# A change to a kernel

A Trainium2 kernel in raw Bass. Each change is traced through the code before it is run; then its result is given, and at the end why.

## The inputs

From the reference program:

~~~python
kernel_name = 'mk_audio_tower_d1_tok_audfeat2048_r4_778e33'
~~~

The reference program's inputs, by name, type and shape:

~~~text
x: float32 [64, 125, 64]
L0_tok_W: float32 [1024, 512]
L0_tok_b: float32 [512]
L0_tok_g1: float32 [1024]
L0_tok_b1: float32 [1024]
L0_tok_g2: float32 [512]
L0_tok_b2: float32 [512]
L0_attn_w_gate: float32 [2816, 512]
L0_attn_g_gate: float32 [512]
L0_attn_w_down: float32 [512, 1408]
L0_attn_g_down: float32 [1408]
L0_ffn_router_w: float32 [32, 512]
L0_ffn_w_gate: float32 [32, 512, 192]
L0_ffn_w_up: float32 [32, 512, 192]
L0_ffn_w_down: float32 [32, 192, 512]
~~~

## The kernel

This version passes the check below. Parts that the changes do not touch are left out, as marked.

~~~python
import concourse.bass as bass
from concourse import mybir
from contextlib import ExitStack
F32 = mybir.dt.float32
F32R = mybir.dt.float32r
BF16 = mybir.dt.bfloat16
F16 = mybir.dt.float16
I32 = mybir.dt.int32
ALU = mybir.AluOpType
ACT = mybir.ActivationFunctionType
AX = mybir.AxisListType
NB, NPATCH, TIN, FEAT = 64, 7, 16, 64
TOK = NB * NPATCH
NG, G = 4, TOK // 4
KIN = TIN * FEAT
KC = KIN // 128
D = 512
DC = D // 128
I1 = 1408
IC = I1 // 128
NE, TOPK, IE = 32, 8, 192
P = 128
# ... lines 23 to 37 stand in the diff
    eng.wait_ge(sem, value)
class Step:
    def __init__(self, k, u, first=False, last=False):
        self.k, self.u, self.first, self.last = k, u, first, last
    def upto(self, d):
        return U * self.k + (self.u + d + 1)
    def tile(self, d):
        return U * self.k + (self.u + d)
    def slot(self, d, n):
        return (self.u + d) % n
    def landed(self, d, each=16):
        return each * self.k + each * ((self.u + d) // U + 1)
    def added(self, d):
        return 16 * (U // 2) * self.k + 16 * ((self.u + d) // 2 + 1)
    def early(self, d):
        return isinstance(self.k, int) and self.u + d < 0
    def beyond(self, d):
        return self.last and self.u + d >= U
def steps_from(eng, more_i, more_ready):
# ... lines 57 to 70 stand in the diff
        def sb(name, shape, dt):
            return ctx.enter_context(nc.sbuf_tensor(name, shape, dt))
        def sem(name):
            return ctx.enter_context(nc.semaphore(name))
        big = sb("big", [128, 22 * D], F32)
        w_in_raw = big[:, :].rearrange("p (b d) -> p b d", b=22)
        vec_row = big[0:1, 0:4 * D]
        at = [0]
        def late(cols, dt=F32):
# ... lines 80 to 89 stand in the diff
        spare = [0]
        def after(cols):
            spare[0] += cols
            assert spare[0] <= DC * I1
# ... lines 94 to 117 stand in the diff
        h = sb("h", [G, NG, D], F32)
        h_work = sb("h_work", [G, 2, D], F32)
        q1_t = sb("q1_t", [128, DC, TOK], BF16)
        bias_bc = sb("bias_bc", [G, D], F32)
# ... lines 122 to 124 left out
        gdn_bc = sb("gdn_bc", [G, I1], F32)
# ... lines 126 to 133 left out
        abs_sum = sb("abs_sum", [128, 8 + DC], F32)
        abs_tot = sb("abs_tot", [128, 2], F32)
        zeros = sb("zeros", [128, ROW], F32)
# ... lines 137 to 139 left out
        ident = sb("ident", [128, 128], F32)
        ident16 = sb("ident16", [128, 128], BF16)
        ident_h = sb("ident_h", [128, 128], F16)
# ... lines 143 to 146 left out
        before = sb("before", [G, NG, TOK], BF16)
        rw_t = sb("rw_t", [128, DC, NE], F32)
# ... lines 149 to 166 left out
        iota_e16 = sb("iota_e16", [NE, 1], F16)
        iota_t = sb("iota_t", [NE, NT], F32)
        before_e = sb("before_e", [NE, NE], F32)
        ones16 = sb("ones16", [NE, 128], F16)
        neg16 = sb("neg16", [1, NE], F16)
        rank_pm = sb("rank_pm", [NE, TOK], F32)
        t_a = sb("t_a", [NE, NT], F32)
        t_b = sb("t_b", [NE, NT], F32)
        t_c = sb("t_c", [NE, NT], F32)
        owner = sb("owner", [NE, NT], F16)
        shift = sb("shift", [NE, NT], F16)
# ... lines 178 to 185 stand in the diff
        hit = sb("hit", [128, TOK], F16)
        idx_f = sb("idx_f", [128, 4], F32)
        idx = sb("idx", [128, 4], I32)
# ... lines 189 to 191 left out
        def bank(b, n=1):
            return ps[:, b:b + n, :].rearrange("p b c -> p (b c)")
        def q2t_parts(g):
            b = 6 if g < 3 else 0
            return ((0, 9), bank(b)), ((9, IC), bank(b + 1))
        def q1t_part(g):
            return ps[:, (4, 4, 7, 6)[g], 0:DC * G // 2]
        def z_bank(g):
            return bank(7 if g < 3 else 2)[0:G, :]
        def low_half(t):
            return t.bitcast(F16)[:, 0::2]
# ... lines 203 to 218 stand in the diff
        ld_patch = sem("ld_patch")
# ... lines 220 to 227 stand in the diff
        ld_part1 = [sem(f"ld_part1_{g}") for g in range(NG)]
        dve_chain = sem("dve_chain")
        pool_chain = sem("pool_chain")
        root_ready = sem("root_ready")
        root_done = sem("root_done")
        consts = sem("consts")
# ... lines 234 to 250 left out
        wt_ready = sem("wt_ready")
        wd_ready = sem("wd_ready")
# ... lines 253 to 263 left out
        q2t_done = sem("q2t_done")
# ... lines 265 to 275 left out
        rows_out = sem("rows_out")
        sums_ready = sem("sums_ready")
# ... lines 278 to 292 left out
        idx_ready = sem("idx_ready")
        add_ready = sem("add_ready")
        gu_done = sem("gu_done")
        xt_done = sem("xt_done")
# ... lines 297 to 313 stand in the diff
        DOWN_PART = [0, 3, 6, 9, 11]
        win_v = w_in.rearrange("p (b d) -> p b d", b=22)
        wdown_v = w_down.rearrange("p (c d) -> p c d", c=IC)
# ... lines 317 to 319 left out
        def store(eng, g, done):
            eng.wait_ge(fin_ready, g + 1)
            eng.dma_start(out_v[g * G:(g + 1) * G, :], part[0][:, g, :]).then_inc(done, 16)
        @block.sync
        def _(sp):
            def load_x(g):
                sp.dma_start(xt[:, g, :], x[g * G:(g + 1) * G, :]).then_inc(ld_x[g], 16)
            def load_down_piece(m):
                a, b = DOWN_PART[m], DOWN_PART[m + 1]
                sp.dma_start(w_down_raw[:, a:b, :], wdown_v[:, a:b, :]).then_inc(ld_wdown[m], 16)
            load_x(0)
            for n in range(2):
                sp.dma_start(raw_flat[:, n * 4 * D:(n + 1) * 4 * D],
                             w_tok.rearrange("(p c) n -> p (c n)", c=KC)[:, n * 4 * D:(n + 1) * 4 * D]
# ... lines 334 to 344 left out
            load_in_piece(3)
            for m in range(4):
                load_down_piece(m)
# ... lines 348 to 416 stand in the diff
        @block.gpsimd
        def _(pool):
            chain = [0]
            def link(ins):
                chain[0] += 1
                ins.then_inc(pool_chain, 1)
                pool.wait_ge(pool_chain, chain[0])
            link(nc.gpsimd.memset(ones[:, :], 1.0))
            link(nc.gpsimd.memset(ident[:, :], 0.0))
            link(nc.gpsimd.affine_select(out=ident[:, :], in_=ident[:, :], compare_op=ALU.not_equal, fill=1.0,
                                         base=0, pattern=[[-1, 128]], channel_multiplier=1))
            link(nc.gpsimd.tensor_copy(ident16[:, :], ident[:, :]))
            nc.gpsimd.tensor_copy(ident_h[:, :], ident[:, :])
# ... lines 430 to 434 left out
            nc.gpsimd.memset(zeros[:, :], 0.0).then_inc(consts, 1)
# ... lines 436 to 443 left out
            def affine(g):
# ... lines 445 to 447 left out
                link(nc.gpsimd.tensor_tensor(h[:, g, :], h[:, g, :], g2_bc[:, :], ALU.mult))
                nc.gpsimd.tensor_tensor(h[:, g, :], h[:, g, :], b2_bc[:, :], ALU.add).then_inc(affine_ready, 1)
            def down_gain(g):
# ... lines 451 to 453 left out
                if g >= 2:
                    pool.wait_ge(q2t_done, g - 1)
                nc.gpsimd.tensor_tensor(swg[:, g % 2, :], swi[:, g % 2, :], gdn_bc[:, :], ALU.mult).then_inc(swg_ready, 1)
            root()
            link(nc.gpsimd.memset(before[:, :, :], 1.0))
            nc.gpsimd.affine_select(out=before[:, :, :], in_=before[:, :, :], compare_op=ALU.is_gt, fill=-1.0,
                                    base=0, pattern=[[-G, NG], [1, TOK]], channel_multiplier=-1).then_inc(consts, 1)
            link(nc.gpsimd.memset(before_e[:, :], 1.0))
            nc.gpsimd.affine_select(out=before_e[:, :], in_=before_e[:, :], compare_op=ALU.is_gt, fill=0.0,
                                    base=0, pattern=[[1, NE]], channel_multiplier=-1).then_inc(consts, 1)
# ... lines 464 to 470 stand in the diff
            def levels_down(m):
                if m == 0:
                    pool.wait_ge(tot_read, 2)
                w = w_down_raw[:, DOWN_PART[m]:DOWN_PART[m + 1], :]
                nc.gpsimd.tensor_scalar(w, w, wscale[:, 1:2], MAGIC, ALU.mult, ALU.add).then_inc(pool_level_ready, 1)
# ... lines 476 to 496 left out
            def gather(st, d):
                if st.beyond(d):
                    return
                s = st.slot(d, 4)
                pool.wait_ge(idx_ready, st.upto(d))
# ... lines 502 to 509 stand in the diff
                s, n = st.slot(d, 4), st.slot(d, 2)
                pool.wait_ge(y_ready, st.upto(d))
                pool.wait_ge(add_ready, st.upto(d))
                wait(pool, added[n], st.added(d - 2))
# ... lines 514 to 520 stand in the diff
            for st in steps_from(pool, more_i, more_ready):
                gather(st, 3)
                scatter(st, -1)
            scatter(Step(st.k, U - 1), 0)
        @block.scalar
        def _(act):
            act.dma_start(vec_row, vecs.rearrange("(a n) -> a n", a=1)).then_inc(ld_vec, 16)
            act.dma_start(gb_c[:, :], gb1).then_inc(ld_patch, 16)
            def spread(n):
                act.wait_ge(bc_done, n + 1)
                dst = (bias_bc, g2_bc, b2_bc, gin_bc)[n]
                nc.scalar.activation(dst[:, :], bank(2 + n)[0:G, :], ACT.Copy).then_inc(bc_ready, 1)
            def patch_half(g):
# ... lines 534 to 538 left out
                for c in range(KC // 2):
                    last = nc.scalar.activation(patch_t[g % 2][:, c, :], patch_bank(g, c), ACT.Identity,
                                                scale=gb_c[:, c:c + 1], bias=gb_c[:, KC + c:KC + c + 1])
# ... lines 542 to 555 left out
            def abs_down(m):
# ... lines 557 to 559 left out
                nc.scalar.activation(junk[:, 0:(b - a) * D], w_down_raw[:, a:b, :].rearrange("p c d -> p (c d)"), ACT.Abs,
                                     accum_out=abs_sum[:, 8 + m:9 + m]).then_inc(abs_down_ready, 1)
            def copy_q1t(g):
                act.wait_ge(q1t_done, g + 1)
                nc.scalar.activation(q1_t[:, :, g * G:(g + 1) * G],
                                     q1t_part(g).bitcast(F16).rearrange("p (c t) -> p c t", c=DC),
                                     ACT.Identity, scale=1024.0, bias=unshift[:, 0:1]).then_inc(q1t_ready, 1)
            def sign_in(n):
                act.wait_ge(level_ready, n + 1)
                nc.scalar.activation(w_t4[:, :, 2 * n * 128:(2 * n + 2) * 128].rearrange("p c (b q) -> p b c q", b=2),
                                     w_in_raw[:, 2 * n:2 * n + 2, :].rearrange("p b (c q) -> p b c q", c=DC), ACT.Sign,
                                     bias=neg_magic[:, 0:1]).then_inc(wt_ready, 1)
            def sign_down(m):
                act.wait_ge(pool_level_ready, m + 1)
                a, b = DOWN_PART[m], DOWN_PART[m + 1]
                nc.scalar.activation(wd_t[:, a:b, :], w_down_raw[:, a:b, :], ACT.Sign, bias=neg_magic[:, 0:1]
                                     ).then_inc(wd_ready, 1)
            def silu1(g):
# ... lines 578 to 581 left out
                nc.scalar.activation(swi[:, g % 2, :], bank(0, 3)[0:G, 0:I1], ACT.Silu, scale=deq[:, g:g + 1]
                                     ).then_inc(sig_ready, 1)
            act.wait_ge(consts, 1)
            prepare(0, ACT.Silu)
# ... lines 586 to 614 left out
            def square2(g):
                act.wait_ge(swi_ready, g + 1)
                scrap(ssq2_ready, g + 1)
                nc.scalar.activation(junk[0:G, 0:I1], swi[:, g % 2, :], ACT.Square, accum_out=ssq[:, 4 + g:5 + g]
                                     ).then_inc(ssq2_ready, 1)
            def scale2(g):
                act.wait_ge(fscale_ready, g + 1)
                nc.scalar.activation(swg[:, g % 2, :], swg[:, g % 2, :], ACT.Identity, scale=fscale[:, g:g + 1],
                                     bias=magic[0:G, 0:1]).then_inc(scaled_ready, 1)
            def copy_q2t(g):
                act.wait_ge(q2t_done, g + 1)
                if g:
                    act.wait_ge(q2t_ready, g)
                for (a, b), src in q2t_parts(g):
                    last = nc.scalar.activation(q2_t[:, a:b, g * G:(g + 1) * G],
                                                src[:, 0:(b - a) * G // 2].bitcast(F16).rearrange("p (c t) -> p c t", t=G),
                                                ACT.Identity, scale=1024.0, bias=unshift[:, 0:1])
                last.then_inc(q2t_ready, 1)
            def copy_xrt(g):
# ... lines 634 to 636 left out
                nc.scalar.activation(xr_t[:, g % 2, :, :], bank(3 + g % 2)[:, 0:DC * G].rearrange("p (c t) -> p c t", c=DC),
                                     ACT.Copy).then_inc(xrt_ready, 1)
# ... lines 639 to 663 left out
            nc.scalar.activation(mask_pm[:, :], bank(7)[0:NE, 0:TOK // 2].bitcast(BF16), ACT.Identity, scale=2.0,
                                 bias=minus_one[0:NE, 0:1]).then_inc(flip_ready, 1)
            prepare(2, ACT.Silu)
            def x_turned(st, d):
                if st.beyond(d):
                    return
                act.wait_ge(xt_done, st.upto(d))
                wait(act, gu_done, st.upto(d - 2))
                nc.scalar.activation(x_t[:, st.slot(d, 2), :, :],
                                     bank(2 + st.slot(d, 2)).rearrange("p (c t) -> p c t", c=4), ACT.Copy
                                     ).then_inc(xt_ready, 1)
            def y_out(st, d):
                if st.early(d):
                    return
# ... lines 678 to 689 stand in the diff
            for g in (1, 3):
                store(act, g, act_out_done)
            act.wait_ge(act_out_done, 16 * 2)
        @block.tensor
        def _(pe):
            def transpose_patch(g):
# ... lines 696 to 699 left out
                for c in range(KC):
                    last = nc.tensor.transpose(patch_bank(g, c), xt[:, g, c::KC], ident[0:G, 0:G])
# ... lines 702 to 722 left out
            def transpose_q1(g):
# ... lines 724 to 731 left out
                for c in range(DC):
                    last = nc.tensor.transpose(q1t_part(g)[:, c * G // 2:(c + 1) * G // 2].bitcast(F16),
                                               low_half(h_work[:, g % 2, c * 128:(c + 1) * 128]), ident_h[0:G, 0:G])
                last.then_inc(q1t_done, 1)
            def total(which):
                if which == 0:
                    pe.wait_ge(abs_in_ready, 8)
                else:
                    pe.wait_ge(abs_down_ready, DC)
# ... lines 741 to 757 left out
            def products(g, half_):
                for a in range(0, I1, 512):
                    w = min(512, I1 - a)
                    if g == 0:
                        pe.wait_ge(wt_ready, -(-(half_ * I1 + a + w) // 256))
                    for c in range(DC):
# ... lines 764 to 767 left out
            def transpose_q2(g):
# ... lines 769 to 773 left out
                for (a, b), dst in q2t_parts(g):
                    if a and g in (1, 2):
                        pe.wait_ge(z_read, g)
                    for c in range(a, b):
                        last = nc.tensor.transpose(dst[:, (c - a) * G // 2:(c - a + 1) * G // 2].bitcast(F16),
                                                   low_half(swg[:, g % 2, c * 128:(c + 1) * 128]), ident_h[0:G, 0:G])
                last.then_inc(q2t_done, 1)
            def mlp_out(g, between=None):
                pe.wait_ge(q2t_ready, g + 1)
                if g == 0:
                    pe.wait_ge(wd_ready, DC)
                for c in range(IC):
                    if between is not None and c == IC // 2:
                        transpose_q2(between)
                    last = nc.tensor.matmul(z_bank(g), q2_t[:, c, g * G:(g + 1) * G], wd_t[:, c, :],
                                            start=c == 0, stop=c == IC - 1)
                last.then_inc(z_done, 1)
            def transpose_row(g):
# ... lines 792 to 794 left out
                for c in range(DC):
                    last = nc.tensor.transpose(bank(3 + g % 2)[:, c * G:(c + 1) * G], rows[:, g, c * 128:(c + 1) * 128],
                                               ident[0:G, 0:G])
                last.then_inc(xrt_done, 1)
            def logits_product(g):
# ... lines 800 to 804 left out
                for c in range(DC):
                    last = nc.tensor.matmul(bank(5 + g % 2)[0:G, 0:NE], xr_t[:, g % 2, c, :], rw_t[:, c, :], start=c == 0, stop=c == DC - 1)
                last.then_inc(logit_done, 1)
            pe.wait_ge(consts, 1)
# ... lines 809 to 846 left out
            logits_product(0)
            logits_product(1)
            transpose_row(2)
# ... lines 850 to 856 stand in the diff
                nc.tensor.transpose(bank(7)[0:NE, g * G // 2:(g + 1) * G // 2].bitcast(BF16), mask[:, g, :],
                                    ident16[0:G, 0:G])
                last = nc.tensor.matmul(bank(0)[0:NE, 0:TOK], mask[:, g, :], before[:, g, :], start=False, stop=g == NG - 1)
            last.then_inc(rank_done, 1)
            def place_row(st, d, b=7):
# ... lines 862 to 864 left out
                wait(pe, idx_ready, st.upto(d - 1))
                if isinstance(t, int):
                    pick = ident16[0:NE, t:t + 1]
                else:
                    pick = owner[:, bass.ds(t, 1)]
# ... lines 870 to 882 stand in the diff
                    return
                s = st.slot(d, 4)
# ... lines 885 to 909 stand in the diff
                             ).then_inc(place_done, 1)
            for t in (1, 2):
                nc.tensor.matmul(bank(3 + t)[:, 0:TOK], ident16[0:NE, t:t + 1].broadcast_to([NE, 128]), place[:, :],
# ... lines 913 to 922 left out
            pe.wait_ge(idx_ready, 3)
            pe.wait_ge(table_ready, 1)
            for st in steps_from(pe, more_i, more_ready):
                place_row(st, 3)
# ... lines 927 to 933 stand in the diff
            chain = [0]
            def link(ins):
                chain[0] += 1
                ins.then_inc(dve_chain, 1)
                dve.wait_ge(dve_chain, chain[0])
            def moments(src, n, slot=0):
# ... lines 940 to 942 left out
                link(nc.vector.bn_aggr(mv[:, slot, :], stats[:, 0:n // 512, :].rearrange("p c s -> p (c s)")))
            powers = [0]
            def power(src, scale, eps):
                return get_power(ask_power(src, scale, eps))
            def ask_power(src, scale, eps):
                n = powers[0]
                powers[0] += 1
                nc.vector.tensor_scalar(root_in[:, n:n + 1], src, scale, eps, ALU.mult, ALU.add).then_inc(root_ready, 1)
# ... lines 951 to 954 left out
            def norm_patch(g):
# ... lines 956 to 958 left out
                nc.vector.tensor_scalar(xt[:, g, :], xt[:, g, :], mv[:, 0, 0:1], rstd[:, 0:1], ALU.subtract, ALU.mult
                                        ).then_inc(xhat_ready, 1)
            def patch_half(g):
# ... lines 962 to 966 left out
                for c in range(KC // 2, KC):
                    last = nc.vector.tensor_scalar(patch_t[g % 2][:, c, :], patch_bank(g, c), gb_c[:, c:c + 1],
                                                   gb_c[:, KC + c:KC + c + 1], ALU.mult, ALU.add)
                last.then_inc(patch_dve, 1)
            def quant_scale(which, g, norm):
                n = 4 * which + g
                link(nc.vector.tensor_scalar(amax[:, n:n + 1], amax[:, n:n + 1], norm[:, 0:1], EPS5, ALU.mult, ALU.max))
                link(nc.vector.reciprocal(qscale[:, :], amax[:, n:n + 1]))
                return nc.vector.tensor_scalar(fscale[:, g:g + 1], qscale[:, :], 127.0, norm[:, 0:1], ALU.mult, ALU.mult)
            def token_sum(g):
# ... lines 977 to 979 left out
                nc.vector.tensor_tensor(h[:, g, :], bank(2 + g % 2)[0:G, :], bias_bc[:, :], ALU.add).then_inc(tok_read, 1)
            def token_norm(g):
# ... lines 982 to 984 left out
                nc.vector.tensor_scalar(h[:, g, :], h[:, g, :], mv[:, 0, 0:1], rstd[:, 0:1], ALU.subtract, ALU.mult
                                        ).then_inc(norm_ready, 1)
            def quantise1(g):
# ... lines 988 to 995 left out
                link(nc.vector.scalar_tensor_tensor(work, h[:, g, :], mv[:, 0, 0:1], gin_bc[:, :], ALU.subtract, ALU.mult))
                link(nc.vector.tensor_reduce(amax[:, g:g + 1], work, AX.X, ALU.max, apply_absolute_value=True))
                link(quant_scale(0, g, get_power(n)))
                nc.vector.tensor_scalar(work, work, fscale[:, g:g + 1], QUANT_MAGIC, ALU.mult, ALU.add).then_inc(q1_ready, 1)
            def weight_scale(which, size, nth):
                dve.wait_ge(tot_done, nth)
                w = slice(which, which + 1)
                link(nc.vector.tensor_reduce(abs_tot[:, w], bank(5)[:, ABS_COLS[which]], AX.X, ALU.add))
                link(nc.vector.tensor_scalar(wmean[:, w], abs_tot[:, w], 1.0 / size, EPS5, ALU.mult, ALU.max))
# ... lines 1005 to 1009 left out
            def levels(n):
                w = w_in_raw[:, 2 * n:2 * n + 2, :]
                nc.vector.tensor_scalar(w, w, wscale[:, 0:1], MAGIC, ALU.mult, ALU.add).then_inc(level_ready, 1)
# ... lines 1013 to 1018 left out
            dve.wait_ge(consts, 1)
# ... lines 1020 to 1055 left out
            def factor2(g):
                n = 4 + g
                dve.wait_ge(swg_ready, g + 1)
                link(nc.vector.tensor_reduce(amax[:, n:n + 1], swg[:, g % 2, :], AX.X, ALU.max, apply_absolute_value=True))
                quant_scale(1, g, get_power(norm2[g])).then_inc(fscale_ready, 1)
            def residual(g):
                dve.wait_ge(z_done, g + 1)
                link(nc.vector.tensor_scalar(deq2[:, :], amax[:, 4 + g:5 + g], 1.0 / 127.0, wmean[0:G, 1:2],
                                             ALU.mult, ALU.mult))
                nc.vector.scalar_tensor_tensor(h[:, g, :], z_bank(g), deq2[:, 0:1], h[:, g, :], ALU.mult, ALU.add
# ... lines 1066 to 1070 left out
            def row(g, n):
                nc.vector.tensor_scalar(rows[:, g, 0:D], h[:, g, :], mv[:, g, 0:1], get_power(n), ALU.subtract, ALU.mult
                                        ).then_inc(row_ready, 1)
            def top(g):
# ... lines 1075 to 1079 left out
                nc.vector.tensor_scalar(neg_max[:, g:g + 1], top8[:, 0:1], -1.0, None, ALU.mult).then_inc(max_ready, 1)
# ... lines 1081 to 1105 left out
            def picked_weights():
# ... lines 1107 to 1109 left out
                for g in range(NG):
                    last = nc.vector.scalar_tensor_tensor(picked[:, g, :], expo[:, g, :], esum[:, g:g + 1], mask[:, g, :],
                                                          ALU.mult, ALU.mult, accum_out=psum8[:, g:g + 1])
                link(last)
                link(nc.vector.reciprocal(psum8[:, :], psum8[:, :]))
                for g in range(NG):
                    last = nc.vector.tensor_scalar(rows[:, g, D:ROW], picked[:, g, :], psum8[:, g:g + 1], None, ALU.mult)
# ... lines 1117 to 1119 left out
            rank = bank(0)[0:NE, 0:TOK]
            nc.vector.tensor_scalar(count[:, :], rank[:, 0:1], -1.0, -2.0 * P, ALU.mult, ALU.add).then_inc(count_ready, 1)
            dve.wait_ge(flip_ready, 1)
            link(nc.vector.scalar_tensor_tensor(rank_pm[:, :], rank, float(P), mask_pm[:, :], ALU.add, ALU.mult))
            dve.wait_ge(count_ready, 1)
            nc.vector.scalar_tensor_tensor(place[:, :], rank_pm[:, :], count[:, 0:1], trow[0:NE, :], ALU.add, ALU.add
                                           ).then_inc(place_ready, 1)
            def find(st, d, b=7):
                if st.beyond(d):
                    return
# ... lines 1130 to 1139 stand in the diff
                    dve.wait_ge(added[st.slot(0, 2)], st.added(-4))
                nc.vector.tensor_copy(add_idx[:, s:s + 1], idx[:, s:s + 1]).then_inc(add_ready, 1)
            zero = Step(0, 0)
            find(zero, 0)
            link(nc.vector.tensor_scalar(n_over[:, :], count[:, :], 0.0, None, ALU.is_gt))
            link(nc.vector.scalar_tensor_tensor(n_over[:, :], count[:, :], float(P), n_over[:, :], ALU.is_gt, ALU.add))
            nc.vector.scalar_tensor_tensor(n_over[:, :], count[:, :], 2.0 * P, n_over[:, :], ALU.is_gt, ALU.add
                                           ).then_inc(over_ready, 1)
            find(zero, 1, 4)
# ... lines 1149 to 1155 stand in the diff
            link(nc.vector.tensor_scalar(t_b[:, :], t_a[:, :], 0.0, None, ALU.is_ge))
            link(nc.vector.scalar_tensor_tensor(t_b[:, :], t_a[:, :], n_over[:, 0:1], t_b[:, :], ALU.is_lt, ALU.mult))
            link(nc.vector.tensor_scalar(t_c[:, :], iota_t[:, :], iota_e[:, 0:1], None, ALU.is_equal))
            link(nc.vector.tensor_tensor(t_c[:, :], t_c[:, :], t_b[:, :], ALU.add))
            link(nc.vector.tensor_copy(owner[:, :], t_c[:, :]))
            link(nc.vector.scalar_tensor_tensor(t_b[:, :], t_a[:, :], 1.0, t_b[:, :], ALU.add, ALU.mult))
            link(nc.vector.tensor_scalar(t_b[:, :], t_b[:, :], 2.0 * P, None, ALU.mult))
            nc.vector.scalar_tensor_tensor(shift[:, :], t_c[:, :], -FAR, t_b[:, :], ALU.mult, ALU.add
                                           ).then_inc(owner_ready, 1)
            dve.wait_ge(tables_done, 1)
            link(nc.vector.tensor_scalar(slots2[:, :], bank(1)[:, 0:NT], iota_far[:, 0:1], None, ALU.add))
            nc.vector.tensor_copy(owner_row[:, :], bank(1)[0:1, NT:2 * NT]).then_inc(table_ready, 1)
            dve.wait_ge(table_ready, 1)
            for st in steps_from(dve, more_i, more_ready):
                t, s = st.tile(0), st.slot(0, 4)
                if isinstance(t, int):
                    gate = got[:, s, D + t:D + t + 1]
# ... lines 1173 to 1188 stand in the diff
                dve.wait_ge(ld_part1[g], 16)
# ... lines 1190 to 1195 stand in the diff
        "in_vecs": np.concatenate([b_tok, g2, b2, g_in]),
        "in_gb1": np.concatenate([g1.reshape(128, KC), b1.reshape(128, KC)], axis=1),
        "in_mlp_w_in": w_in.reshape(22, 128, DC, 128).transpose(3, 0, 2, 1).reshape(128, 22 * D),
# ... lines 1199 to 1207 stand in the diff
         "L0_ffn_w_down"]
def kernel(**inputs):
    import concourse.bacc as bacc
    import numpy as np
# ... lines 1212 to 1214 left out
    for name, a in laid_out(*[np.asarray(inputs[n]) for n in _ARGS]).items():
        arrays[name] = np.ascontiguousarray(a)
        args.append(nc.dram_tensor(name, a.shape, mybir.dt.from_np(a.dtype), kind="ExternalInput").ap())
    out = nc.dram_tensor("out_0", (NB, NPATCH, D), F32, kind="ExternalOutput").ap()
    program(nc, *args, out)
    r = run_bass_kernel_spmd(nc, [arrays], core_ids=[0])
    return r.results[0]["out_0"]
~~~

## The check

Each version is built for the chip and then run in the instruction-level simulator with its race detector on. The run must end, and the outputs must be finite and agree with the reference within bounds. A version can fail by a data race, a semaphore race, a deadlock, NaN or inf, wrong values, a read of memory that it has not written, or a refusal by the build. The simulator fills memory that was never written with NaN and refuses most reads of bytes that still belong to an earlier tile.

## Change 1, to the kernel above

~~~diff
--- before.py
+++ after.py
@@ -23,15 +23,18 @@
 NT = 64
 ROW = D + NE
 ROWS = P + TOK
-IH = IE // 2
-WG = 2 * 4 * IE
-WCOLS = WG + 2 * D
+IB = IE - P
+WG = 2 * DC * IE
+WCOLS = WG + D
+PAIR = 2 * WCOLS + D
 MAGIC = 1.5 * 2.0 ** 23
 QUANT_MAGIC = MAGIC + 0x3E00
 FAR = 1024.0
-U = 4
+NO_TOKEN = 1024
+U = 8
 EPS6, EPS5 = 1e-6, 1e-5
 N_ROOTS = 6 * NG
+HS = 2
 def wait(eng, sem, value):
     if isinstance(value, int) and value <= 0:
         return
@@ -57,14 +60,14 @@
     for u in range(U):
         yield Step(0, u, first=True)
     eng.wait_ge(more_ready, 1)
-    last = eng.value_load(more_i[0:1, 0:1], min_val=0, max_val=7) + (NE // U - 1)
+    last = eng.value_load(more_i[0:1, 0:1], min_val=0, max_val=4) + (NE // U - 1)
     with eng.Fori(1, last) as k:
         for u in range(U):
             yield Step(k, u)
     for u in range(U):
         yield Step(last, u, last=True)
-def program(nc, x, w_tok, vecs, gb1, w_in, w_down, g_down, w_router, we_gate, we_up, we_down, out):
-    rows_dram = nc.dram_tensor("token_rows", (ROWS, ROW), F32).ap()
+def program(nc, x, w_tok, vecs, gb1, w_in, w_down, g_down, w_router, we_main, we_rest, out):
+    rows_dram = nc.dram_tensor("token_rows", (TOK, ROW), F32).ap()
     acc_dram = [nc.dram_tensor(f"sum{n}", (ROWS, D), F32).ap() for n in range(2)]
     ctx = ExitStack()
     with ctx:
@@ -80,10 +83,11 @@
             at[0] += cols
             return big[:, at[0] - cols:at[0]].bitcast(dt) if dt != F32 else big[:, at[0] - cols:at[0]]
         rows = late(NG * ROW)[0:G, :].rearrange("p (g r) -> p g r", g=NG)
-        got = late(4 * ROW).rearrange("p (s r) -> p s r", s=4)
         mask_pm = late(TOK)[0:NE, :]
+        lent = late(2 * I1)
+        swg = lent[0:G, :].rearrange("p (s i) -> p s i", s=2)
+        got = lent[:, 0:4 * ROW].rearrange("p (s r) -> p s r", s=4)
         assert at[0] <= 11 * D
-        swg = big[0:G, 11 * D:11 * D + 2 * I1].rearrange("p (s i) -> p s i", s=2)
         w_t = sb("w_t", [128, DC * 2 * I1], BF16)
         w_t4 = w_t[:, :].rearrange("p (c o) -> p c o", c=DC)
         w_t32 = w_t[:, :].bitcast(F32)
@@ -94,24 +98,21 @@
             return w_t32[:, spare[0] - cols:spare[0]]
         xr_t = after(2 * DC * G).rearrange("p (s c t) -> p s c t", s=2, c=DC)
         x_t = after(2 * DC * P).rearrange("p (s c t) -> p s c t", s=2, c=DC)
-        h_t = after(2 * 2 * P)[0:IH, :].rearrange("p (s c t) -> p s c t", s=2, c=2)
-        hid = after(2 * IE).rearrange("p (s i) -> p s i", s=2)
-        sg = after(IE)
+        h_t = after(HS * 2 * P).rearrange("p (s c t) -> p s c t", s=HS, c=2)
+        sg = after(2 * P).rearrange("p (c t) -> p c t", c=2)
         y = after(4 * D).rearrange("p (s d) -> p s d", s=4)
         place = after(TOK // 2).bitcast(F16)[0:NE, :]
         wd_t = sb("wd_t", [128, IC, D], BF16)
-        ring = sb("ring", [128, 4, WCOLS], F32)
-        ring_flat = ring[:, :, :].rearrange("p s c -> p (s c)")
+        ring_flat = sb("ring", [128, PAIR + IC * D], F32)
         xt = ring_flat[0:G, 0:NG * KIN].rearrange("p (g k) -> p g k", g=NG)
-        w_down_raw = ring_flat[:, 4 * WCOLS - IC * D:4 * WCOLS].rearrange("p (c d) -> p c d", c=IC)
-        part = [ring_flat[0:G, n * WCOLS:n * WCOLS + NG * D].rearrange("p (g d) -> p g d", g=NG) for n in range(2)]
-        raw = sb("raw", [128, 2, WCOLS], F32)
-        raw_flat = raw[:, :, :].rearrange("p s c -> p (s c)")
+        w_down_raw = ring_flat[:, PAIR:PAIR + IC * D].rearrange("p (c d) -> p c d", c=IC)
+        part = [ring_flat[0:G, n * NG * D:(n + 1) * NG * D].rearrange("p (g d) -> p g d", g=NG) for n in range(2)]
+        raw_flat = sb("raw", [128, PAIR], F32)
         wtok_raw = raw_flat[:, 0:KC * D].rearrange("p (c n) -> p c n", c=KC)
         swi = raw_flat[0:G, 0:2 * I1].rearrange("p (s i) -> p s i", s=2)
-        first_slot = [ring[:, n, :] for n in range(4)]
-        loop_slot = [big[:, 11 * D + 2 * I1:11 * D + 2 * I1 + WCOLS], raw[:, 0, :], raw[:, 1, :],
-                     big[:, 11 * D:11 * D + WG]]
+        pairs = [ring_flat[:, 0:PAIR], big[:, 11 * D:11 * D + PAIR], ring_flat[:, PAIR:2 * PAIR], raw_flat[:, 0:PAIR]]
+        slots = [pairs[u // 2][:, u % 2 * WCOLS:(u % 2 + 1) * WCOLS] for u in range(U)]
+        slot_rest = [pairs[u // 2][u % 2 * IB:(u % 2 + 1) * IB, 2 * WCOLS:PAIR] for u in range(U)]
         turned = sb("turned", [128, IC * TOK // 2], F32)
         patch_t = [turned[:, n * KC * G:(n + 1) * KC * G].rearrange("p (b t) -> p b t", b=KC) for n in range(2)]
         q2_t = turned[:, :].bitcast(BF16).rearrange("p (c t) -> p c t", c=IC)
@@ -178,8 +179,10 @@
         owner_row = sb("owner_row", [1, NT], I32)
         moref = sb("moref", [1, 1], F32)
         more_i = sb("more_i", [1, 1], I32)
-        trow = sb("trow", [128, TOK], F16)
-        iota_p = sb("iota_p", [128, 1], F32)
+        trow = sb("trow", [NE, TOK], F16)
+        token = sb("token", [128, TOK], F16)
+        trash = sb("trash", [128, 1], F32)
+        gate_w = sb("gate_w", [128, 4], F32)
         iota_p2 = sb("iota_p2", [128, 1], F32)
         iota_far = sb("iota_far", [128, 1], F32)
         slots2 = sb("slots2", [128, NT], F32)
@@ -203,16 +206,8 @@
         def patch_bank(g, c):
             b = (0, 6)[g % 2]
             return ps[:, b + c // 4, (c % 4) * G:(c % 4 + 1) * G]
-        def gate_up_of(slot):
-            return slot[:, 0:WG].rearrange("p (n c i) -> p n c i", n=2, c=4)
-        def down_of(slot):
-            return slot[0:IH, WG:WCOLS].rearrange("p (c d) -> p c d", c=2)
-        def slot_of(st, d):
-            u = (st.u + d) % U
-            return first_slot[u] if isinstance(st.k, int) and st.u + d < U else loop_slot[u]
-        def down_slot_of(st, d):
-            u = (st.u + d) % U
-            return first_slot[u] if u == U - 1 else slot_of(st, d)
+        def rest_rows(st, d):
+            return slice((st.u + d) % 2 * IB, ((st.u + d) % 2 + 1) * IB)
         ld_x = [sem(f"ld_x{g}") for g in range(NG)]
         ld_wtok = [sem(f"ld_wtok{n}") for n in range(2)]
         ld_vec = sem("ld_vec")
@@ -220,8 +215,7 @@
         ld_late = sem("ld_late")
         ld_win = [sem(f"ld_win{n}") for n in range(4)]
         ld_wdown = [sem(f"ld_wdown{n}") for n in range(DC)]
-        ld_gu = [sem(f"ld_gu{n}") for n in range(U)]
-        ld_dn = [sem(f"ld_dn{n}") for n in range(U)]
+        ld_we = [sem(f"ld_we{n}") for n in range(U)]
         ld_got = [sem(f"ld_got{n}") for n in range(4)]
         added = [sem(f"added{n}") for n in range(2)]
         ld_part0 = sem("ld_part0")
@@ -297,17 +291,12 @@
         xt_ready = sem("xt_ready")
         silu_ready = sem("silu_ready")
         hid_ready = sem("hid_ready")
-        ht_done = sem("ht_done")
-        ht_ready = sem("ht_ready")
         y_done = sem("y_done")
         y_ready = sem("y_ready")
         fin_ready = sem("fin_ready")
         out_done = sem("out_done")
         act_out_done = sem("act_out_done")
         block = ctx.enter_context(nc.Block())
-        we_gate_v = we_gate.rearrange("e (p c) i -> e p (c i)", c=4)
-        we_up_v = we_up.rearrange("e (p c) i -> e p (c i)", c=4)
-        we_down_v = we_down.rearrange("e (p c) d -> e p (c d)", c=2)
         ABS_COLS = (slice(0, 8), slice(8, 8 + DC))
         ABS_PART = [0, 3, 6, 9, 11, 14, 17, 20, 22]
         WIN_PART = [0, 6, 11, 17, 22]
@@ -348,69 +337,55 @@
             sp.dma_start(gdn_bc[:, :], bcast(g_down, I1)).then_inc(ld_late, 16)
             sp.dma_start(rw_t[:, :, :], w_router.rearrange("p (c e) -> p c e", c=DC)).then_inc(ld_late, 16)
             sp.wait_ge(consts, 1)
-            sp.dma_start(rows_dram[0:P, :], zeros[:, :]).then_inc(rows_out, 16)
             for n in range(2):
-                sp.dma_start(acc_dram[n][0:P, :], zeros[:, 0:D]).then_inc(sums_ready, 16)
+                sp.dma_start(acc_dram[n][TOK:ROWS, :], zeros[:, 0:D]).then_inc(sums_ready, 16)
             for g in range(NG):
-                sp.dma_start(acc_dram[1][P + g * G:P + (g + 1) * G, :], zeros[0:G, 0:D]).then_inc(sums_ready, 16)
-            def load_gate_up(slot, e, u):
-                sp.dma_start(slot[:, 0:WG // 2], we_gate_v[e, :, :]).then_inc(ld_gu[u], 16)
-                sp.dma_start(slot[:, WG // 2:WG], we_up_v[e, :, :]).then_inc(ld_gu[u], 16)
-            def load_down(slot, e, u):
-                sp.dma_start(slot[0:IH, WG:WCOLS], we_down_v[e, :, :]).then_inc(ld_dn[u], 16)
-            def load_expert(t):
-                slot = first_slot[t] if t < U else loop_slot[t % U]
-                load_gate_up(slot, t, t % U)
-                if t < 2 * U - 1:
-                    load_down(slot, t, t % U)
+                sp.dma_start(acc_dram[1][g * G:(g + 1) * G, :], zeros[0:G, 0:D]).then_inc(sums_ready, 16)
+            def load_expert(e, u):
+                sp.dma_start(slots[u], we_main[e, :, :]).then_inc(ld_we[u], 16)
+                sp.dma_start(slot_rest[u], we_rest[e, :, :]).then_inc(ld_we[u], 16)
             sp.wait_ge(t1_done, NG)
-            load_expert(0)
-            sp.wait_ge(wd_ready, 1)
-            load_expert(1)
+            load_expert(0, 0)
+            load_expert(1, 1)
+            sp.wait_ge(wt_ready, 11)
+            load_expert(2, 2)
+            load_expert(3, 3)
             sp.wait_ge(wd_ready, DC)
-            load_expert(2)
-            load_expert(3)
-            sp.wait_ge(wt_ready, 11)
-            sp.wait_ge(ld_gu[0], 32)
-            sp.wait_ge(ld_dn[0], 16)
-            load_expert(4)
+            load_expert(4, 4)
+            load_expert(5, 5)
             sp.wait_ge(swg_ready, NG)
             sp.wait_ge(ssq2_ready, NG)
-            for t in (5, 6):
-                sp.wait_ge(ld_gu[t % U], 32)
-                sp.wait_ge(ld_dn[t % U], 16)
-                load_expert(t)
-            sp.wait_ge(q2t_done, NG)
-            sp.wait_ge(ld_gu[3], 32)
-            load_expert(7)
+            load_expert(6, 6)
+            load_expert(7, 7)
             for g in range(NG):
                 sp.wait_ge(row_ready, g + 1)
-                sp.dma_start(rows_dram[P + g * G:P + (g + 1) * G, 0:D], rows[:, g, 0:D]).then_inc(rows_out, 16)
+                sp.dma_start(rows_dram[g * G:(g + 1) * G, 0:D], rows[:, g, 0:D]).then_inc(rows_out, 16)
             sp.wait_ge(gate_ready, 1)
-            sp.dma_start(rows_dram[P:ROWS, :].rearrange("(g p) r -> p g r", g=NG)[:, :, D:ROW], rows[:, :, D:ROW]
+            sp.dma_start(rows_dram[:, :].rearrange("(g p) r -> p g r", g=NG)[:, :, D:ROW], rows[:, :, D:ROW]
                          ).then_inc(rows_out, 16)
             for g in range(NG):
-                sp.dma_start(acc_dram[0][P + g * G:P + (g + 1) * G, :], h[:, g, :]).then_inc(sums_ready, 16)
+                sp.dma_start(acc_dram[0][g * G:(g + 1) * G, :], h[:, g, :]).then_inc(sums_ready, 16)
             sp.wait_ge(table_ready, 1)
             sp.wait_ge(more_ready, 1)
-            last = sp.value_load(more_i[0:1, 0:1], min_val=0, max_val=7) + (NE // U - 1)
-            sp.wait_ge(y_done, U)
-            load_down(first_slot[U - 1], 2 * U - 1, U - 1)
+            last = sp.value_load(more_i[0:1, 0:1], min_val=0, max_val=4) + (NE // U - 1)
             with sp.Fori(1, last) as k:
                 for u in range(U):
-                    st = Step(k, u)
+                    st = Step(k - 1, u)
                     e = sp.value_load(owner_row[0:1, bass.ds(st.tile(U), 1)], min_val=0, max_val=NE - 1)
-                    sp.wait_ge(gu_done, st.upto(0))
-                    load_gate_up(loop_slot[u], bass.ds(e, 1), u)
                     sp.wait_ge(y_done, st.upto(0))
-                    load_down(first_slot[u] if u == U - 1 else loop_slot[u], bass.ds(e, 1), u)
+                    load_expert(bass.ds(e, 1), u)
+            for u in range(U):
+                st = Step(last - 1, u)
+                e = sp.value_load(owner_row[0:1, bass.ds(st.tile(U), 1)], min_val=0, max_val=NE - 1)
+                sp.wait_ge(y_done, st.upto(0))
+                load_expert(bass.ds(e, 1), u)
             end = Step(last, U - 1)
             sp.wait_ge(added[0], end.added(-1))
             for g in range(NG):
-                sp.dma_start(part[0][:, g, :], acc_dram[0][P + g * G:P + (g + 1) * G, :]).then_inc(ld_part0, 16)
+                sp.dma_start(part[0][:, g, :], acc_dram[0][g * G:(g + 1) * G, :]).then_inc(ld_part0, 16)
             sp.wait_ge(added[1], end.added(0))
             for g in range(NG):
-                sp.dma_start(part[1][:, g, :], acc_dram[1][P + g * G:P + (g + 1) * G, :]).then_inc(ld_part1[g], 16)
+                sp.dma_start(part[1][:, g, :], acc_dram[1][g * G:(g + 1) * G, :]).then_inc(ld_part1[g], 16)
             for g in (0, 2):
                 store(sp, g, out_done)
             sp.wait_ge(out_done, 16 * 2)
@@ -464,7 +439,8 @@
             nc.gpsimd.memset(ones16[:, :], 1.0).then_inc(consts, 1)
             nc.gpsimd.memset(neg16[:, :], -1.0).then_inc(consts, 1)
             for t, pattern, base, mult in ((iota_e, [[0, 1]], 0, 1), (iota_e16, [[0, 1]], 0, 1), (iota_t, [[1, NT]], 0, 0),
-                                           (trow, [[1, TOK]], P, 0), (iota_p, [[0, 1]], 0, 1), (iota_p2, [[0, 1]], 0, 2),
+                                           (trow, [[1, TOK]], P, 0), (trash, [[0, 1]], TOK, 1), (token, [[1, TOK]], -NO_TOKEN, 0),
+                                           (iota_p2, [[0, 1]], 0, 2),
                                            (iota_far, [[0, 1]], int(FAR), 2)):
                 nc.gpsimd.iota(t[:, :], pattern=pattern, base=base, channel_multiplier=mult,
                                allow_small_or_imprecise_dtypes=True).then_inc(consts, 1)
@@ -502,8 +478,8 @@
                 wait(pool, hid_ready, st.upto(d - 4))
                 pool.sem_inc(gather_go, 1)
                 nc.gpsimd.indirect_dma_start(got[:, s, :], None, rows_dram[:, :],
-                                             bass.IndirectOffsetOnAxis(ap=idx[:, s:s + 1], axis=0)
-                                             ).then_inc(ld_got[s], 16)
+                                             bass.IndirectOffsetOnAxis(ap=idx[:, s:s + 1], axis=0),
+                                             bounds_check=TOK - 1, oob_is_err=False).then_inc(ld_got[s], 16)
             def scatter(st, d):
                 if st.early(d):
                     return
@@ -514,7 +490,7 @@
                 pool.sem_inc(scatter_go, 1)
                 nc.gpsimd.indirect_dma_start(acc_dram[n][:, :], bass.IndirectOffsetOnAxis(ap=add_idx[:, s:s + 1], axis=0),
                                              y[:, s, :], None, compute_op=ALU.add).then_inc(added[n], 16)
-            pool.wait_ge(rows_out, 16 * (NG + 2))
+            pool.wait_ge(rows_out, 16 * (NG + 1))
             for d in range(3):
                 gather(Step(0, 0), d)
             pool.wait_ge(sums_ready, 16 * (2 * NG + 2))
@@ -678,12 +654,14 @@
                 act.wait_ge(y_done, st.upto(d))
                 if not st.early(d - 4):
                     act.wait_ge(added[st.slot(d, 2)], st.added(d - 4))
-                nc.scalar.activation(y[:, st.slot(d, 4), :], bank(4 + st.slot(d, 2)), ACT.Copy).then_inc(y_ready, 1)
+                nc.scalar.activation(y[:, st.slot(d, 4), :], bank(4 + st.slot(d, 2)), ACT.Identity,
+                                     scale=gate_w[:, st.slot(d, 4):st.slot(d, 4) + 1]).then_inc(y_ready, 1)
             x_turned(Step(0, 0), 0)
             for st in steps_from(act, more_i, more_ready):
                 act.wait_ge(gu_done, st.upto(0))
                 wait(act, hid_ready, st.upto(-1))
-                nc.scalar.activation(sg[:, :], bank(st.slot(0, 2))[:, 0:IE], ACT.Silu).then_inc(silu_ready, 1)
+                nc.scalar.activation(sg[:, 0, :], bank(st.slot(0, 2))[:, 0:P], ACT.Silu)
+                nc.scalar.activation(sg[IB:P, 1, :], bank(st.slot(0, 2))[0:IB, 2 * P:3 * P], ACT.Silu).then_inc(silu_ready, 1)
                 x_turned(st, 1)
                 y_out(st, -1)
             y_out(Step(st.k, U - 1), 0)
@@ -850,7 +828,7 @@
             transpose_row(3)
             logits_product(2)
             logits_product(3)
-            pe.wait_ge(consts, 12)
+            pe.wait_ge(consts, 13)
             nc.tensor.matmul(bank(0)[0:NE, 0:TOK], neg16[:, :], trow[0:1, :], start=True, stop=False)
             for g in range(NG):
                 pe.wait_ge(mask_ready, g + 1)
@@ -870,13 +848,14 @@
                 nc.tensor.matmul(bank(b)[:, 0:TOK], pick.broadcast_to([NE, 128]), place[:, :], start=True, stop=True
                                  ).then_inc(place_done, 1)
             def gate_up(st):
-                wg = gate_up_of(slot_of(st, 0))
+                wg = slots[st.u][:, 0:WG].rearrange("p (c o) -> p c o", c=DC)
                 pe.wait_ge(xt_ready, st.upto(0))
-                pe.wait_ge(ld_gu[st.u], st.landed(0, 32))
+                pe.wait_ge(ld_we[st.u], st.landed(0, 32))
                 wait(pe, hid_ready, st.upto(-2))
-                dst = bank(st.slot(0, 2))[:, 0:2 * IE].rearrange("p (n i) -> p n i", n=2)
-                for c in range(4):
-                    last = nc.tensor.matmul(dst, x_t[:, st.slot(0, 2), c, :], wg[:, :, c, :], start=c == 0, stop=c == 3)
+                for o in range(0, 3 * P, P):
+                    for c in range(DC):
+                        last = nc.tensor.matmul(bank(st.slot(0, 2))[:, o:o + P], wg[:, c, o:o + P], x_t[:, st.slot(0, 2), c, :],
+                                                start=c == 0, stop=c == DC - 1)
                 last.then_inc(gu_done, 1)
             def transpose_x(st, d):
                 if st.beyond(d):
@@ -885,25 +864,18 @@
                 pe.wait_ge(ld_got[s], st.landed(d))
                 wait(pe, xt_ready, st.upto(d - 2))
                 for c in range(4):
-                    last = nc.tensor.transpose(bank(2 + st.slot(d, 2))[:, c * P:(c + 1) * P], got[:, s, c:D:4], ident[:, :])
+                    last = nc.tensor.transpose(bank(2 + st.slot(d, 2))[:, c * P:(c + 1) * P], got[:, s, c * P:(c + 1) * P], ident[:, :])
                 last.then_inc(xt_done, 1)
             def down(st, d):
                 if st.early(d):
                     return
-                wd = down_of(down_slot_of(st, d))
-                pe.wait_ge(ht_ready, st.upto(d))
-                pe.wait_ge(ld_dn[st.slot(d, U)], st.landed(d))
+                u, rest = (st.u + d) % U, rest_rows(st, d)
+                pe.wait_ge(hid_ready, st.upto(d))
                 wait(pe, y_ready, st.upto(d - 2))
-                for c in range(2):
-                    last = nc.tensor.matmul(bank(4 + st.slot(d, 2)), h_t[:, st.slot(d, 2), c, :], wd[:, c, :],
-                                            start=c == 0, stop=c == 1)
-                last.then_inc(y_done, 1)
-            def transpose_h(st):
-                pe.wait_ge(hid_ready, st.upto(0))
-                wait(pe, ht_ready, st.upto(-1))
-                for c in range(2):
-                    last = nc.tensor.transpose(bank(6)[0:IH, c * P:(c + 1) * P], hid[:, st.slot(0, 2), c::2], ident[:, :])
-                last.then_inc(ht_done, 1)
+                nc.tensor.matmul(bank(4 + st.slot(d, 2)), h_t[:, st.slot(d, HS), 0, :], slots[u][:, WG:WCOLS],
+                                 start=True, stop=False)
+                nc.tensor.matmul(bank(4 + st.slot(d, 2)), h_t[rest, st.slot(d, HS), 1, :], slot_rest[u],
+                                 start=False, stop=True).then_inc(y_done, 1)
             zero = Step(0, 0)
             pe.wait_ge(place_ready, 1)
             nc.tensor.matmul(bank(7)[:, 0:TOK], ident16[0:NE, 0:1].broadcast_to([NE, 128]), place[:, :], start=True, stop=True
@@ -927,7 +899,6 @@
                 gate_up(st)
                 transpose_x(st, 1)
                 down(st, -1)
-                transpose_h(st)
             down(Step(st.k, U - 1), 0)
         @block.vector
         def _(dve):
@@ -1130,10 +1101,11 @@
                 t, s = st.tile(d), st.slot(d, 4)
                 mine = iota_p2[:, 0:1] if isinstance(t, int) else slots2[:, bass.ds(t, 1)]
                 dve.wait_ge(place_done, st.upto(d))
-                nc.vector.scalar_tensor_tensor(hit[:, :], bank(b)[:, 0:TOK], mine, trow[:, :], ALU.is_equal, ALU.mult,
+                nc.vector.scalar_tensor_tensor(hit[:, :], bank(b)[:, 0:TOK], mine, token[:, :], ALU.is_equal, ALU.mult,
                                                accum_out=idx_f[:, s:s + 1]).then_inc(hit_ready, 1)
                 dve.wait_ge(hit_ready, st.upto(d))
-                nc.vector.tensor_scalar(idx[:, s:s + 1], idx_f[:, s:s + 1], iota_p[:, 0:1], None, ALU.max).then_inc(idx_ready, 1)
+                nc.vector.tensor_scalar(idx[:, s:s + 1], idx_f[:, s:s + 1], float(NO_TOKEN), trash[:, 0:1], ALU.add, ALU.min
+                                        ).then_inc(idx_ready, 1)
             def keep(st):
                 s = st.slot(0, 4)
                 if not st.early(-4):
@@ -1149,7 +1121,7 @@
             find(zero, 2, 5)
             dve.wait_ge(start_done, 1)
             link(nc.vector.tensor_scalar(start[:, :], bank(6)[0:NE, 0:1], float(NE), None, ALU.add))
-            link(nc.vector.tensor_scalar(moref[:, :], bank(6)[0:1, 1:2], 0.25, 0.375, ALU.mult, ALU.add))
+            link(nc.vector.tensor_scalar(moref[:, :], bank(6)[0:1, 1:2], 0.125, 0.4375, ALU.mult, ALU.add))
             link(nc.vector.tensor_scalar(moref[:, :], moref[:, :], MAGIC, -MAGIC, ALU.add, ALU.add))
             nc.vector.tensor_copy(more_i[:, :], moref[:, :]).then_inc(more_ready, 1)
             link(nc.vector.tensor_scalar(t_a[:, :], iota_t[:, :], start[:, 0:1], None, ALU.subtract))
@@ -1173,16 +1145,15 @@
                 else:
                     e = dve.value_load(owner_row[0:1, bass.ds(t, 1)], min_val=0, max_val=NE - 1)
                     gate = got[:, s, bass.ds(e + D, 1)]
+                dve.wait_ge(ld_got[s], st.landed(0))
+                wait(dve, y_ready, st.upto(-4))
+                nc.vector.tensor_copy(gate_w[:, s:s + 1], gate)
                 dve.wait_ge(silu_ready, st.upto(0))
-                dve.wait_ge(ld_got[s], st.landed(0))
-                wait(dve, ht_done, st.upto(-2))
-                nc.vector.scalar_tensor_tensor(hid[:, st.slot(0, 2), :], bank(st.slot(0, 2))[:, IE:2 * IE], gate, sg[:, :],
-                                               ALU.mult, ALU.mult).then_inc(hid_ready, 1)
+                wait(dve, y_done, st.upto(-HS))
+                nc.vector.tensor_tensor(h_t[:, st.slot(0, HS), 0, :], bank(st.slot(0, 2))[:, P:2 * P], sg[:, 0, :], ALU.mult)
+                nc.vector.tensor_tensor(h_t[rest_rows(st, 0), st.slot(0, HS), 1, :], bank(st.slot(0, 2))[IB:P, 2 * P:3 * P],
+                                        sg[IB:P, 1, :], ALU.mult).then_inc(hid_ready, 1)
                 find(st, 3)
-                dve.wait_ge(ht_done, st.upto(0))
-                wait(dve, y_done, st.upto(-2))
-                nc.vector.tensor_copy(h_t[:, st.slot(0, 2), :, :], bank(6)[0:IH, 0:2 * P].rearrange("p (c t) -> p c t", c=2)
-                                      ).then_inc(ht_ready, 1)
                 keep(st)
             dve.wait_ge(ld_part0, 16 * NG)
             for g in range(NG):
@@ -1190,6 +1161,8 @@
                 nc.vector.tensor_tensor(part[0][:, g, :], part[0][:, g, :], part[1][:, g, :], ALU.add).then_inc(fin_ready, 1)
 def laid_out(x, w_tok, b_tok, g1, b1, g2, b2, w_in, g_in, w_down, g_down, w_router, we_gate, we_up, we_down):
     import numpy as np
+    blocks = np.concatenate([we_gate[:, :, :P], we_up[:, :, :P], we_gate[:, :, P:], we_up[:, :, P:]], axis=2)
+    main = [blocks.reshape(NE, DC, P, 2 * IE).transpose(0, 2, 1, 3).reshape(NE, P, WG), we_down[:, :P, :]]
     return {
         "in_x": x[:, 0:NPATCH * TIN, :].reshape(TOK, KIN),
         "in_tok_w": w_tok,
@@ -1199,9 +1172,8 @@
         "in_mlp_w_down": w_down.T.reshape(IC, 128, D).transpose(1, 0, 2).reshape(128, IC * D),
         "in_mlp_g_down": g_down,
         "in_router_w": w_router.T.reshape(DC, 128, NE).transpose(1, 0, 2).reshape(128, DC * NE),
-        "in_ffn_w_gate": we_gate,
-        "in_ffn_w_up": we_up,
-        "in_ffn_w_down": we_down,
+        "in_ffn_main": np.concatenate(main, axis=2),
+        "in_ffn_rest": we_down[:, P:, :],
     }
 _ARGS = ["x", "L0_tok_W", "L0_tok_b", "L0_tok_g1", "L0_tok_b1", "L0_tok_g2", "L0_tok_b2", "L0_attn_w_gate",
          "L0_attn_g_gate", "L0_attn_w_down", "L0_attn_g_down", "L0_ffn_router_w", "L0_ffn_w_gate", "L0_ffn_w_up",
~~~

### Trace

1. The diff, hunk by hunk:
   - Constants: `U` 4 to 8, `WCOLS` 2048, `PAIR` 4608, `IB` 64, new `HS`, `NO_TOKEN`.
   - `steps_from`: `max_val=4`. DRAM: `token_rows` loses its P spare rows.
   - SBUF: `got` and `swg` share `lent`; `h_t`, `sg`, `ring_flat`, `raw_flat`, `pairs`, `slots` and `slot_rest` are re-laid; `hid` goes. New tiles are `token`, `trash`, `gate_w`; `trow` shrinks to NE rows.
   - Semaphores: `ld_we[8]` replaces `ld_gu`/`ld_dn`; `ht_done`/`ht_ready` go.
   - Sync queue: row offsets, expert loads, loop. Pool: iotas, bounds-checked gather, `rows_out` count.
   - ACT: two Silu, gate scaling in `y_out`. PE: `gate_up`, `transpose_x`, `down`. DVE: `find`, `moref`, gate copy, products. Host layout.

2. Space in the aliased buffers. `big`: rows 2176 + mask_pm 448 + lent 2816 = 5440, within 11*D = 5632. `pairs[1]` ends at 5632 + 4608 = 10240 of 11264. `ring_flat` is 4608 + 5632 = 10240 columns, as the old ring of 4 * 2560 was, and `pairs[2]` ends at 9216. In `w_t32` the pieces are 896 + 1024 + 512 + 256 + 2048 + 224 = 4960 of 5632. All fit.

3. Do the early expert loads overwrite live data? Pair 0 covers columns 0 to 4607 and `xt` 0 to 4095; `t1_done, NG` precedes both loads, though its increment is among left-out lines. `w_down_raw` starts at 4608, so pair 0 misses it. Pair 1 follows `wt_ready, 11`, every `sign_in`. Pair 2 follows `wd_ready, DC`. Pair 3 follows `swg_ready` and `ssq2_ready` at NG, the readers of `swi`. These close.

4. The loop of loads. `Step(k - 1, u)` at k = 1, u = 0 gives tile(U) = 8 and waits `y_done >= 1`, the last reader of slot 0. The final trip uses `last - 1` and tiles 8*last to 8*last + 7, at most 63 with last = 7, inside NT = 64. Each load adds 32 to `ld_we[u]`, and `landed(0, 32)` is 32(k + 1) with one use per slot per trip. `moref` gives x/8 + 0.4375 rounded: 0, 1, 8, 9 become 0, 1, 1, 2, a ceiling. This closes.

5. Indices. A hit sums to j - 1024, exact in fp16, and adding 1024 gives j; no hit gives min(1024, 448 + p) = 448 + p. The trash rows 448 to 575 exist in `acc_dram` and are zeroed; the gather skips them under `bounds_check=TOK - 1`. Does a skipped row leave unwritten bytes in `got`? The whole of `big` was filled by `w_in` on 128 partitions, so stale rows hold finite numbers near 1.26e7 at most. Their products end up near 1e21, finite, and go to trash rows nobody reads. `rows_out` now totals 16 * (4 + 1), and `sums_ready` is still 10 transfers. These close.

6. The expert mathematics. Host blocks are gate[:128], up[:128], gate[128:], up[128:], with d = c*128 + p, matching `got[:, s, c * P:(c + 1) * P]`. Chunk three puts gate on partitions 0–63 and up on 64–127; Silu lands on `sg[IB:P, 1, :]`, beside up. `h_t[rest, ...]` and `slot_rest[u]` start at the same partition, 0 or 64. The three groups in one bank run one after another; by the Trainium skill's PSUM page `first_mm` clears bits, not data, so finished groups survive. The result fits 384 of 512 columns.

7. Waits for the removed `hid` path. DVE waits `silu_ready`, then `y_done` at upto(-2) before writing `h_t`; `down` waits `hid_ready`; `gate_w` is written before `hid_ready` and read after `y_done`, and its reuse waits `y_ready` at upto(-4). `sg` reuse waits `hid_ready` at upto(-1). These close.

8. What else depends on U? `Step` is unchanged. `added` uses U // 2 for two slots: for tile 8k + u it counts 4k + u // 2 + 1, right. `landed` is `each * self.k + each * ((self.u + d) // U + 1)`, one increment per slot per trip of U. It is used for `ld_got[s]`, with `s = st.slot(d, 4)` and `ld_got` still four semaphores: `ld_got = [sem(f"ld_got{n}") for n in range(4)]`. With U = 4 that was one use per slot per trip; with U = 8 it is two.

9. By hand for slot 0. Tile 0's gather takes `ld_got[0]` to 16, tile 4's to 32, tile 8's to 48. PE at u = 3 calls `transpose_x(st, 1)` for tile 4: s = 0, landed(1) = 16 * 0 + 16 * (4 // 8 + 1) = 16. Tile 0 already met that. Tile 8, asked from u = 7 of trip 0, gives 16 * (8 // 8 + 1) = 32, met by tile 4. In a middle trip, k = 2, u = 4 (tile 20, sixth use of slot 0) needs 96 and the wait asks 48. DVE's `dve.wait_ge(ld_got[s], st.landed(0))` has the same values.

10. Does another wait order tile 4's gather before PE's read? The gather waits `idx_ready >= 5` and `hid_ready >= 1`, is issued on the pool queue and signals completion only through `ld_got[0]`. `gather_go` is incremented before the DMA starts, so it cannot show landing. `idx_ready` comes before the gather. `wait(pe, xt_ready, st.upto(d - 2))` concerns x_t of tile 2. The DMA page of the Trainium skill makes the full completion count the only evidence that data landed. So nothing printed orders the gather's write of `got[:, 0, :]` with PE's transposes or with DVE's `gate_w` copy. PE can read the row of tile 0, or a half-written row.

11. Is the fault instead a semaphore race? For tile 4 the wait asks 16, which PE and DVE each already waited for at tile 0, and tile 4's gather is issued only after that, behind `hid_ready >= 1`. The unordered accesses to `got` are the direct defect. Wrong values would follow on some schedules.

12. Weighing: layouts, indices and the expert products hold, and the riskier aliasing of `got` over `swg` is ordered through `rows_out`. The `ld_got` threshold is short from tile 4 on, in every run, so the detector should report an unordered DMA write against a PE or DVE read of `got`. The forecast is a data race, with wrong values second.

Verdict before the run: it fails with a data race (chance of passing: 4 in 100).

### Result

The version failed with a data race.

~~~text
RaceCondition: Single-core race (core 0)
READ(big) without proper synchronization with prior op WRITE(big) that updates ld_got0 to 32, but this READ only waited on ld_got0 >= 16. The prior op is SDMA packets on SWDGE queue 0 (qPoolDynamic) engines 0,1,2,3,4,5,6,7,8,9,10,11,12,13,14,15 (#4 on engine 0).
Prior Instruction I-742 :  PL DMACopy out=[dt.float32@big_set+2624:[[11264, 128], [1, 544]]] in=[dt.float32@token_rows_set:[[544, 448], [1, 544]], dt.int32@idx_set:[[4, 128], [1, 1]], R[Pool_val_447_740]] queue=qPoolDynamic mode=Copy oob_is_err=False cce_op=AluOpType.bypass single_packet=False ant_dge_precooked=False  update:S[ld_got0]+=16
Current Instruction I-2111 :  PE Matmult wait:S[xt_ready]>=3 out=[dt.float32@ps_set+1024:[[4096, 128], [1, 128]]] in=[dt.float32@ident_set:[[128, 128], [1, 128]], dt.float32@big_set+2624:[[11264, 128], [1, 128]]] start_tensor_calc=True stop_tensor_calc=True is_transpose=True tile_size=(128, 128) tile_position=(0, 0) 
~~~

## Trying a fix

Steps 8 to 10 found it: offset 2624 of `big` is `got` slot 0, I-742 is the gather that takes `ld_got0` to 32 (tile 4), and I-2111, with `xt_ready` >= 3, is tile 4's transpose, which waited for only 16. Both `ld_got` waits need counts per four slots.

~~~diff
--- before.py
+++ after.py
@@ -49,6 +49,6 @@
     def slot(self, d, n):
         return (self.u + d) % n
-    def landed(self, d, each=16):
-        return each * self.k + each * ((self.u + d) // U + 1)
+    def landed(self, d, each=16, n=U):
+        return each * (U // n) * self.k + each * ((self.u + d) // n + 1)
     def added(self, d):
         return 16 * (U // 2) * self.k + 16 * ((self.u + d) // 2 + 1)
@@ -862,5 +862,5 @@
                     return
                 s = st.slot(d, 4)
-                pe.wait_ge(ld_got[s], st.landed(d))
+                pe.wait_ge(ld_got[s], st.landed(d, n=4))
                 wait(pe, xt_ready, st.upto(d - 2))
                 for c in range(4):
@@ -1146,5 +1146,5 @@
                     e = dve.value_load(owner_row[0:1, bass.ds(t, 1)], min_val=0, max_val=NE - 1)
                     gate = got[:, s, bass.ds(e + D, 1)]
-                dve.wait_ge(ld_got[s], st.landed(0))
+                dve.wait_ge(ld_got[s], st.landed(0, n=4))
                 wait(dve, y_ready, st.upto(-4))
                 nc.vector.tensor_copy(gate_w[:, s:s + 1], gate)
~~~

Tile 4 now waits for 32, tile 8 for 48 and tile 20 for 96, while `ld_we` keeps its count. The next gather into a slot follows `hid_ready` of the tile four back, which DVE signals after the full wait, so its increment is ordered and no deadlock arises. No space changes. The main risk is a second fault behind the first, in the new expert loop or the rows that the bounds check skips. Chance of passing: 83 in 100.

The patched version passed the check.

The patched version passed, which confirms that the per-slot counts close the reported race; it was not run on a chip. The patch cures the fault and adds no more order than landing requires. It gives up nothing of the change: `U = 8` and the four `got` slots stay. The DVE hunk mends the second printed reader of `ld_got`, but no run tested it alone.

## Why change 1 failed

The deciding rule comes from the DMA page of the Trainium skill: only the full completion count shows that a transfer's data has landed. Before the change, U = 4 equalled the number of `ld_got` semaphores, so one use per trip made `landed` exact. On a chip the short wait could let PE or DVE read rows that the slot's previous tile, four tiles back, left there, although no chip run shows it.

The trace in hindsight. The forecast of a data race was right. Step 8 decided it by setting two uses of each `ld_got` slot per trip against `landed`. Step 9 gave the exact pair, and step 10 ruled out `idx_ready`, `gather_go` and `xt_ready` as the missing order. Step 3 rests partly on the left-out increments of `t1_done`, as it says. The sizes near 1e21 in step 5 are an estimate. The patched version keeps the re-laid buffers, the bounds-checked gather and the trash rows, so the simulator accepts them there; that settles nothing about a chip. DVE's short wait, also named in step 9, is not in the message, but the patch changes it as well.

To carry over. When an unroll factor changes, recompute every wait formula that uses it against the slot count of its own semaphore: here four `ld_got` semaphores were still counted as though each were used once per U tiles.
